# Attention output projection: how many of its eight contraction slices use the split float32r path instead of plain float32

A Trainium2 kernel in raw Bass, reviewed for correctness before it was run.

## The reference

~~~python
import numpy as np
import jax
import jax.numpy as jnp
def _softmax(x, axis=-1):
    return jax.nn.softmax(x, axis=axis)
def _gelu(x):
    return jax.nn.gelu(x, approximate=True)
def _silu(x):
    return jax.nn.silu(x)
def _sigmoid(x):
    return jax.nn.sigmoid(x)
def _layernorm(x, axis=-1, eps=1e-05):
    m = jnp.mean(x, axis=axis, keepdims=True)
    v = jnp.var(x, axis=axis, keepdims=True)
    return (x - m) / jnp.sqrt(v + eps)
def _scatter_add(tgt, idx, src, axis=0):
    return tgt.at[idx].add(src)
def _segment_sum(src, seg, n):
    return jax.ops.segment_sum(src, seg, n)
kernel_name = 'mk_audio_tower_d1_tok_audfeat512_r4_2a58a2'
def setup_inputs(seed: int=0):
    np.random.seed(seed)
    _w = jnp.asarray
    def _rec_inputs():
        import jax
        import jax.numpy as jnp
        _rk = jax.random.key(seed)
        x = -0.000392918 + 0.999932 * jax.random.normal(jax.random.fold_in(_rk, 1), (128, 750, 32), jnp.float32)
        return x
    x = _rec_inputs()
    def _L0_tok_setup():
        import jax, jax.numpy as jnp
        import numpy as np
        PATCH_LEN = 16
        STRIDE = 8
        key = jax.random.key(seed)
        k1, k2, k3 = jax.random.split(key, 3)
        B, L, F = (128, 1024, 32)
        d_model = 128
        d_in = PATCH_LEN * F
        x = jax.random.normal(k1, (B, L, F), dtype=jnp.float32)
        W = jax.random.normal(k2, (d_in, d_model), dtype=jnp.float32) / np.sqrt(d_in)
        b = jax.random.normal(k3, (d_model,), dtype=jnp.float32) / np.sqrt(d_in)
        return {'x': x, 'W': W, 'b': b}
    _L0_tok_all = _L0_tok_setup()
    _L0_tok_in = {k: v for k, v in _L0_tok_all.items() if k in ('W', 'b')}
    del _L0_tok_all
    def _L0_attn_setup():
        import jax, jax.numpy as jnp
        import numpy as np
        B, S, D, H, E = (8, 256, 128, 8, 64)
        key = jax.random.key(seed)
        k0, k1, k2, k3, k4 = jax.random.split(key, 5)
        x = jax.random.normal(k0, (B, S, D), dtype=jnp.float32)
        Wq = jax.random.normal(k1, (H, D, E), dtype=jnp.float32) * 0.05
        Wk = jax.random.normal(k2, (H, D, E), dtype=jnp.float32) * 0.05
        Wv = jax.random.normal(k3, (H, D, D), dtype=jnp.float32) * 0.05
        Wlt = jax.random.normal(k4, (H * D, D), dtype=jnp.float32) * 0.05
        return {'x': x, 'Wq': Wq, 'Wk': Wk, 'Wv': Wv, 'Wlt': Wlt}
    _L0_attn_all = _L0_attn_setup()
    _L0_attn_in = {k: v for k, v in _L0_attn_all.items() if k in ('Wq', 'Wk', 'Wv', 'Wlt')}
    del _L0_attn_all
    def _L0_ffn_setup():
        import jax, jax.numpy as jnp
        import numpy as np
        B, S, D, F, E, K = (64, 128, 128, 512, 8, 2)
        key = jax.random.key(seed)
        k0, k1, k2, k3 = jax.random.split(key, 4)
        x = jax.random.normal(k0, (B, S, D), dtype=jnp.float32)
        Wr = jax.random.normal(k1, (D, E), dtype=jnp.float32) * D ** (-0.5)
        br = jnp.zeros((E,), dtype=jnp.float32)
        W1 = jax.random.normal(k2, (E, D, F), dtype=jnp.float32) * D ** (-0.5)
        b1 = jnp.zeros((E, F), dtype=jnp.float32)
        W2 = jax.random.normal(k3, (E, F, D), dtype=jnp.float32) * F ** (-0.5)
        b2 = jnp.zeros((E, D), dtype=jnp.float32)
        return {'x': x, 'Wr': Wr, 'br': br, 'W1': W1, 'b1': b1, 'W2': W2, 'b2': b2}
    _L0_ffn_all = _L0_ffn_setup()
    _L0_ffn_in = {k: v for k, v in _L0_ffn_all.items() if k in ('Wr', 'br', 'W1', 'b1', 'W2', 'b2')}
    del _L0_ffn_all
    return {'x': x, 'L0_tok_W': _L0_tok_in['W'], 'L0_tok_b': _L0_tok_in['b'], 'L0_attn_Wq': _L0_attn_in['Wq'], 'L0_attn_Wk': _L0_attn_in['Wk'], 'L0_attn_Wv': _L0_attn_in['Wv'], 'L0_attn_Wlt': _L0_attn_in['Wlt'], 'L0_ffn_Wr': _L0_ffn_in['Wr'], 'L0_ffn_br': _L0_ffn_in['br'], 'L0_ffn_W1': _L0_ffn_in['W1'], 'L0_ffn_b1': _L0_ffn_in['b1'], 'L0_ffn_W2': _L0_ffn_in['W2'], 'L0_ffn_b2': _L0_ffn_in['b2']}
def reference(x, L0_tok_W, L0_tok_b, L0_attn_Wq, L0_attn_Wk, L0_attn_Wv, L0_attn_Wlt, L0_ffn_Wr, L0_ffn_br, L0_ffn_W1, L0_ffn_b1, L0_ffn_W2, L0_ffn_b2):
    import jax
    import jax.numpy as jnp
    def _L0_tok_ref(x, W, b):
        import jax, jax.numpy as jnp
        import numpy as np
        PATCH_LEN = 16
        STRIDE = 8
        B, L, F = x.shape
        n_patches = (L - PATCH_LEN) // STRIDE + 1
        idx = jnp.arange(n_patches)[:, None] * STRIDE + jnp.arange(PATCH_LEN)[None, :]
        patches = x[:, idx, :]
        patches = patches.reshape(B, n_patches, PATCH_LEN * F)
        return jnp.einsum('bpk,kd->bpd', patches, W) + b
    def _L0_attn_ref(x, Wq, Wk, Wv, Wlt):
        import jax, jax.numpy as jnp
        import numpy as np
        B, S, D, H, E = (8, 256, 128, 8, 64)
        b, s, d = x.shape
        h, _, e = Wq.shape
        q = jnp.einsum('bsd,hde->bhse', x, Wq)
        k = jnp.einsum('bsd,hde->bhse', x, Wk)
        v = jnp.einsum('bsd,hdf->bhsf', x, Wv)
        s_a = jnp.einsum('bhie,bhje->bhij', k, q) / e
        attn = jax.nn.softmax(s_a, axis=-1)
        ax = jnp.einsum('bhtf,bhit->bhfi', v, attn)
        a_x = ax.transpose(0, 2, 1, 3).reshape(b, d, h * s)
        a_flat = a_x.reshape(-1, h * d)
        out = a_flat @ Wlt
        return out.reshape(b, s, d)
    def _L0_ffn_ref(x, Wr, br, W1, b1, W2, b2):
        import jax, jax.numpy as jnp
        import numpy as np
        B, S, D, F, E, K = (64, 128, 128, 512, 8, 2)
        orig_shape = x.shape
        t = x.reshape(-1, orig_shape[-1])
        logits = t @ Wr + br
        gates = jax.nn.softmax(logits, axis=-1)
        top_vals, top_idx = jax.lax.top_k(gates, K)
        top_vals = top_vals / top_vals.sum(axis=-1, keepdims=True)
        onehot = jax.nn.one_hot(top_idx, E, dtype=t.dtype)
        combine = jnp.einsum('tk,tke->te', top_vals, onehot)
        out = jnp.zeros_like(t)
        for e in range(E):
            h = jax.nn.relu(t @ W1[e] + b1[e])
            y = h @ W2[e] + b2[e]
            out = out + combine[:, e:e + 1] * y
        return out.reshape(orig_shape)
    h = _L0_tok_ref(x, L0_tok_W, L0_tok_b)
    h = h + _L0_attn_ref(_layernorm(h, axis=-1), L0_attn_Wq, L0_attn_Wk, L0_attn_Wv, L0_attn_Wlt)
    h = h + _L0_ffn_ref(_layernorm(h, axis=-1), L0_ffn_Wr, L0_ffn_br, L0_ffn_W1, L0_ffn_b1, L0_ffn_W2, L0_ffn_b2)
    return h
_drawn_inputs = setup_inputs
def setup_inputs(seed=0):
    import zlib
    import numpy as np
    out = dict(_drawn_inputs(seed))
    spreads = {'L0_ffn_br': (0.0, 0.1), 'L0_ffn_b1': (0.0, 0.1), 'L0_ffn_b2': (0.0, 0.1)}
    factors = {}
    for name, (base, spread) in spreads.items():
        noise = np.random.default_rng([zlib.crc32(name.encode()), seed]).standard_normal(out[name].shape)
        drawn = base * np.exp(spread * noise) if base else spread * noise
        out[name] = jnp.asarray(drawn.astype(out[name].dtype))
    for name, factor in factors.items():
        out[name] = (out[name] * factor).astype(out[name].dtype)
    return out
~~~

## The kernel before

This version passed the check below.

Parts that the change does not touch are left out, as marked.

~~~python
from contextlib import ExitStack
import concourse.bass as bass
from concourse import mybir
ALU = mybir.AluOpType
ACT = mybir.ActivationFunctionType
F32 = mybir.dt.float32
F32R = mybir.dt.float32r
I32 = mybir.dt.int32
AX_X = mybir.AxisListType.X
P = 128
B, L, FEAT = 128, 750, 32
PATCH, STRIDE = 16, 8
S = (L - PATCH) // STRIDE + 1
D = 128
H, E = 8, 64
NE, FF = 8, 512
FC = FF // P
EPS = 1e-5
T = B * S
ROW = STRIDE * FEAT
NROW = S + 1
KC = ROW // P
GB = 4
NG = B // GB
GT = GB * S
HH = H // 2
UN = 2 * GB
WARM = 4
LAG_S, LAG_T, LAG_TK, LAG_M, LAG_V = 1, 2, 3, 4, 8
CT = 512
NCH = T // CT
RT = CT // P
NT = T // P
TURNS = 4
LAG_P = 2
HL = 6
AC = H * D // P
LW = D + NE + 1
ROWW = D + 2
TT = 512
TR = TT // P
ROOM = T + TT
TILES = 2 * T // TT + NE - 1
SPARE_ROW = NE * ROOM
SPARE = NE - 1
SORTED_ROWS = SPARE_ROW + SPARE * TT
CEIL = -(-SPARE * TR * ROWW // D)
Y_ROWS = 2 * T + (NE + SPARE) * TT
EARLY = 12
WIDE = 32
BY_TENSOR = tuple(range(3, 23, 4))
TBANKS = 4
LOWS, HIGHS = 3, 2
HT = TT // 2
STAR = 5
HALVES = 7
UNITS = T // HT
PAIRED = 2 * HALVES
FULLS = TILES - STAR - HALVES
SEGS = 2 * NE
XRING = 6
WRING = 3
W1B = 2 * FF
WB = FC * 2 * D
SETUP = 9
REST = TILES - STAR
UNROLLED = 4 * XRING
HALF_TILES = tuple(STAR + 1 + 2 * i for i in range(HALVES))
READY = 9
BY_DVE = tuple(c for c in range(NCH) if c not in BY_TENSOR)
TABLE_SET = 9
assert 2 * T % TT == 0 and T % CT == 0 and GT <= 512 and HH * S == GT and H * S * D == S * H * D
def at_least(eng, sem, value):
    if isinstance(value, int) and value <= 0:
        return
    eng.wait_ge(sem, value)
def back(g, k, lag):
    k -= lag
    while k < 0:
        g, k = g - 1, k + UN
    return g, k
def rows_of_tile(n):
    return HT // P if isinstance(n, int) and n in HALF_TILES else TR
def results_sent(n):
    if isinstance(n, int):
        return 16 * sum(rows_of_tile(m) for m in range(n % 2, n + 1, 2))
    return None
SHORT = 16 * HALVES * (TR - HT // P)
def prepared(g, k):
    return UN * (g - 1) + k - 3 if isinstance(g, int) and g < WARM else -1
def exists(g):
    return not isinstance(g, int) or 0 <= g < NG
def build(nc, x, tok_w, tok_b, wq, wk, wv, wlt, wr, br, w1, b1, w2, b2, out):
    ax_dram = nc.dram_tensor("ax_scratch", (T * H * D,), F32, kind="Internal").ap()
    h_dram = nc.dram_tensor("h_scratch", (D, T), F32, kind="Internal").ap()
    sorted_dram = nc.dram_tensor("sorted_scratch", (SORTED_ROWS, ROWW), F32, kind="Internal").ap()
    y_dram = nc.dram_tensor("y_scratch", (Y_ROWS, D), F32, kind="Internal").ap()
    h_turns = h_dram.rearrange("d (r t) -> d r t", r=RT)
    ax_in = ax_dram.rearrange("(b f h i) -> b f h i", f=D, h=H, i=S)
    ax_rows = ax_dram.rearrange("(t c) -> t c", c=H * D)
    x_rows = x.rearrange("b l f -> b (l f)")
    with ExitStack() as ctx, nc.allow_non_contiguous_dma("biases once"):
        def sb(name, shape, dt=F32, stack=ctx):
            return stack.enter_context(nc.sbuf_tensor(name, shape, dt))
        def sem(name):
            return ctx.enter_context(nc.semaphore(name))
        ident = sb("ident", [P, P])
        center = sb("center", [P, P])
        average = sb("average", [P, 1])
        ones = sb("ones", [P, P])
        turnw = sb("turnw", [D, LW])
        before, wrc = turnw[:, 0:P], turnw[:, D:LW]
        closing = ExitStack()
        ylt = sb("ylt", [P, EARLY - 8, RT, D], stack=closing)
        closing.close()
        listing = ExitStack()
        holds = sb("holds", [1, NE, UNITS], stack=listing)
        past = sb("past", [1, REST, SEGS], stack=listing)
        jumps = sb("jumps", [1, REST, SEGS], stack=listing)
        ahead = sb("ahead", [1, REST], stack=listing)
        unit = sb("unit", [1, REST], stack=listing)
        behind = sb("behind", [1, FULLS], stack=listing)
        over = sb("over", [1, FULLS], stack=listing)
        twice = sb("twice", [1, FULLS], stack=listing)
        seg_end = sb("seg_end", [1, SEGS], stack=listing)
        jump = sb("jump", [1, SEGS], stack=listing)
        units = sb("units", [1, NE], stack=listing)
        pairs = sb("pairs", [1, NE], stack=listing)
        few = sb("few", [1, 3], stack=listing)
        odd, odd_by_half, split, whole, broken, odd_from, spare_from = (
            sb(n, [1, 1], stack=listing) for n in ("odd", "odd_by_half", "split", "whole", "broken", "odd_from", "spare_from"))
        listing.close()
        wlt_h = sb("wlt_h", [P, AC, D], F32R)
        wlt_l = sb("wlt_l", [P, AC, D], F32R)
        wlt_f = sb("wlt_f", [P, AC - HL, D])
        last = ExitStack()
        ywide = sb("ywide", [P, WIDE, RT, D], stack=last)
        last.close()
        w1s = sb("w1s", [D, NE, W1B], F32R)
        loading = ExitStack()
        w2room = sb("w2room", [P, NE, WB], stack=loading)
        loading.close()
        w2s = sb("w2s", [P, NE, WB], F32R)
        w2raw, w2split = (t[:].rearrange("p e (c h d) -> p e c h d", c=FC, h=2) for t in (w2room, w2s))
        b2T = sb("b2T", [D, NE])
        wrs = sb("wrs", [D, NE])
        brs = sb("brs", [P, NE])
        before_r = sb("before_r", [P, P], F32R)
        ones_r = sb("ones_r", [P, P], F32R)
        power = sb("power", [P, GB])
        rank = sb("rank", [P, RT, NE])
        hidden = ExitStack()
        hid_h = sb("hid_h", [P, FC, TT], F32R, stack=hidden)
        hid_l = sb("hid_l", [P, FC, TT], F32R, stack=hidden)
        hidden.close()
        arow0 = sb("arow0", [P, RT, H * D])
        raw = arow0[:].rearrange("p r n -> p (r n)")
        hch0 = sb("hch0", [D, CT])
        first = ExitStack()
        tokw = sb("tokw", [P, 2 * KC, D], stack=first)
        tokb = sb("tokb", [D, 1], stack=first)
        pair_h = sb("pair_h", [D, H, D], F32R, stack=first)
        pair_l = sb("pair_l", [D, H, D], F32R, stack=first)
        wv_h = sb("wv_h", [D, H, D], F32R, stack=first)
        wv_l = sb("wv_l", [D, H, D], F32R, stack=first)
        w1last_b = sb("w1last_b", [P, NE // 2 * FF], stack=first)
        xin = sb("xin", [NROW, 2, GB, ROW], stack=first)
        xT = sb("xT", [P, KC, GB, NROW], stack=first)
        hT = sb("hT", [D, GT], stack=first)
        sixes = sb("sixes", [S, GB, 6], stack=first)
        moments = sb("moments", [S, GB, 2], stack=first)
        varA = sb("varA", [S, GB], stack=first)
        rstdA = sb("rstdA", [S, GB], stack=first)
        xcent = sb("xcent", [S, GB, D], stack=first)
        xtok = sb("xtok", [S, GB, D], stack=first)
        xnT = sb("xnT", [D, 2, GT], stack=first)
        xn_h = sb("xn_h", [D, GT], F32R, stack=first)
        xn_l = sb("xn_l", [D, GT], F32R, stack=first)
        xtok_h = sb("xtok_h", [S, 2, GB, D], F32R, stack=first)
        xtok_l = sb("xtok_l", [S, 2, GB, D], F32R, stack=first)
        z = sb("z", [D, GB, H, S], stack=first)
        peak = sb("peak", [S, 2, HH], stack=first)
        cent = sb("cent", [S, 2, HH, S], stack=first)
        expo = sb("expo", [S, 2, HH, S], stack=first)
        total = sb("total", [S, 2, HH], stack=first)
        inv = sb("inv", [S, 2, HH], stack=first)
        prob = sb("prob", [S, 2, HH, S], stack=first)
        probT_h = sb("probT_h", [S, 2, HH, S], F32R, stack=first)
        probT_l = sb("probT_l", [S, 2, HH, S], F32R, stack=first)
        mix_room = w2s[:].rearrange("p e n -> p (e n)")
        mix_h, mix_l = (mix_room[:, j * H * GT:(j + 1) * H * GT].rearrange("d (h b i) -> d h b i", h=H, b=GB)
                        for j in (0, 1))
        sb("clear", [D, 2992], stack=first)
        val = sb("val", [D, 2, GB, HH, S], stack=first)
        hP = sb("hP", [D, RT, GT // RT], stack=first)
        w1last_a = w2room[:].rearrange("p e n -> p (e n)")[:, 2 * H * GT:2 * H * GT + NE // 2 * FF]
        w1last = (w1last_a, w1last_b[:])
        wv_raw = val[:].rearrange("d a b h i -> d (a b h i)")[:, 0:H * D].rearrange("d (h f) -> d h f", h=H)
        first.close()
        h1tok = sb("h1tok", [P, NT, D])
        padi = sb("padi", [1, NE], I32)
        whosei = sb("whosei", [1, TILES], I32)
        wherei = sb("wherei", [1, TILES], I32)
        fillers = sb("fillers", [1, 2, 2])
        real = sb("real", [1, 2, 2], I32)
        second = ExitStack()
        arow = [arow0, sb("arow1", [P, RT, H * D], stack=second)]
        hch = [hch0, sb("hch1", [D, CT], stack=second)]
        aT_h = sb("aT_h", [P, TURNS, CT], F32R, stack=second)
        aT_l = sb("aT_l", [P, TURNS, CT], F32R, stack=second)
        aT_f = sb("aT_f", [P, AC - HL, CT], stack=second)
        h1 = sb("h1", [D, 2, CT], stack=second)
        square = sb("square", [P, RT, D], stack=second)
        sb("behind_tiles", [P, 1072], stack=second)
        lgraw = sb("lgraw", [P, RT, NE + 1], stack=second)
        lean = lgraw[:, :, NE]
        varB = sb("varB", [P, RT], stack=second)
        rstdB = sb("rstdB", [P, 2, RT], stack=second)
        shift = sb("shift", [P, 2, RT], stack=second)
        lg = sb("lg", [P, RT, NE], stack=second)
        eq = sb("eq", [P, RT, NE], stack=second)
        key = sb("key", [P, RT, NE], stack=second)
        one = sb("one", [P, 2, RT, NE], stack=second)
        mask_line = sb("mask_line", [P, 2 * RT, NE], F32R, stack=second)
        mask = mask_line[:, RT - 1:2 * RT - 1]
        upto = sb("upto", [P, RT, NE], F32R, stack=second)
        place = sb("place", [P, RT, NE], stack=second)
        top = sb("top", [P, 12, RT], stack=second)
        base = sb("base", [P, NE], stack=second)
        seat = sb("seat", [P, 2, RT, NE], stack=second)
        posf = sb("posf", [P, 2, RT], stack=second)
        posi = sb("posi", [P, 2, 2, RT], I32, stack=second)
        trow = sb("trow", [P, 2, 2, RT, ROWW], stack=second)
        blank = sb("blank", [P, 2, TR, ROWW], stack=second)
        spare_rows = h1tok[:, NT - CEIL:NT].rearrange("p n d -> p (n d)")[:, 0:SPARE * TR * ROWW].rearrange(
            "p (k r w) -> p k r w", k=SPARE, r=TR)
# ... lines 237 to 267 left out
        bank = [ctx.enter_context(nc.psum_tensor(f"bank{i}", [P, 512], F32))[:] for i in (0, 1)]
        pair_ps = ctx.enter_context(nc.psum_tensor("pair_ps", [P, 1024], F32))
        bank += [pair_ps[:, 0:512], pair_ps[:, 512:1024]]
        bank += [ctx.enter_context(nc.psum_tensor(f"bank{i}", [P, 512], F32))[:] for i in (4, 5, 6, 7)]
# ... lines 272 to 326 left out
        Z_FIRST = {6: 9, 7: 11}
        Z_MID = {2: 5, 3: 7, 5: 8}
        Z_THEN = {1: 4, 2: 6, 6: 10}
        NR = 25
# ... lines 331 to 539 left out
        def _(pool):
# ... lines 541 to 656 left out
            LAID = laid[0]
# ... lines 658 to 717 left out
        def _(act):
            A = nc.scalar.activation
# ... lines 720 to 809 left out
            def keep_aTh(c, j):
                m = AC * c + j
                at_least(act, aT_done, m + 1)
                at_least(act, proj_done, m - TURNS + 1)
                dst = aT_h[:, j % TURNS] if j < HL else aT_f[:, j - HL]
                A(dst, turn_ps[j % TURNS][:], ACT.Copy).then_inc(aTh_kept, 1)
            def keep_logits(c):
# ... lines 817 to 928 left out
        def _(dve):
            V = nc.vector
# ... lines 931 to 971 left out
            def split_rest(k):
# ... lines 973 to 980 left out
                if k == 2:
                    dve.wait_ge(split_lt, 1)
                    V.tensor_tensor(wlt_l[:], lt, wlt_h[:].bitcast(F32), ALU.subtract).then_inc(split_lt, 1)
                    V.tensor_copy(wlt_f[:], lt[:, HL:AC]).then_inc(split_lt, 1)
                if k == 3:
                    dve.wait_ge(ws_v, 16)
# ... lines 987 to 1130 left out
            V.tensor_copy(turnw[:, 0:D], ident[:]).then_inc(wrc_kept, 1)
            for j in range(HL):
                keep_aTl(0, j)
            first_part_over(dve)
# ... lines 1135 to 1165 left out
            CHOSEN = 16
            def chunk(c, i, q, more):
# ... lines 1168 to 1171 left out
                for j in range(AC):
                    if j == 4:
                        keep_var2(c)
                    if more and 0 < j < HL:
                        keep_aTl(c + 1, j)
                    if j == 0 and after_first:
# ... lines 1178 to 1332 left out
        def _(pe):
# ... lines 1334 to 1460 left out
            def turn_a(c, j, q):
# ... lines 1462 to 1467 left out
                if j >= TURNS:
                    at_least(pe, aTl_kept, HL * c + j - TURNS + 1)
                elif j + TURNS < HL:
                    at_least(pe, aTl_kept, HL * (c - 1) + j + TURNS + 1)
                else:
                    at_least(pe, aTh_kept, m - TURNS + 1)
# ... lines 1474 to 1476 left out
            def project(c, j):
# ... lines 1478 to 1480 left out
                at_least(pe, aTh_kept, m + 1)
                if j >= HL:
                    mm(proj_ps[:], wlt_f[:, j - HL], aT_f[:, j - HL], start=False, stop=j == AC - 1).then_inc(proj_done, 1)
                    return
                at_least(pe, aTl_kept, HL * c + j + 1)
                three(proj_ps[:], wlt_h[:, j], wlt_l[:, j], aT_h[:, j % TURNS], aT_l[:, j % TURNS],
                      j == 0, False).then_inc(proj_done, 1)
# ... lines 1488 to 1613 left out
_INS = ['x', 'L0_tok_W', 'L0_tok_b', 'L0_attn_Wq', 'L0_attn_Wk', 'L0_attn_Wv', 'L0_attn_Wlt', 'L0_ffn_Wr',
        'L0_ffn_br', 'L0_ffn_W1', 'L0_ffn_b1', 'L0_ffn_W2', 'L0_ffn_b2']
def kernel(**inputs):
# ... lines 1617 to 1622 left out
    for name in _INS:
        a = _np.ascontiguousarray(inputs[name])
        arrays[f"in_{name}_dram"] = a
        args.append(nc.dram_tensor(f"in_{name}_dram", a.shape, _mybir.dt.from_np(a.dtype), kind="ExternalInput").ap())
    args.append(nc.dram_tensor("out_0_dram", (T, D), F32, kind="ExternalOutput").ap())
# ... lines 1628 to 1631 left out
~~~

## The change

The projection by `Wlt` contracts H*D = 1024 rows in AC = 8 slices of 128. The first HL slices are split into a high and a low float32r part and multiplied by `three`; the remaining slices run as single float32 matmuls from `wlt_f` and `aT_f`. Raising HL from 6 to 7 moves one more slice onto the split path, changing the balance between TensorE time and the low-part work on VectorE. `wlt_f` and `aT_f` shrink to one slice each, and the semaphore targets, which are written in terms of HL, follow.

~~~diff
--- before.py
+++ after.py
@@ -32,9 +32,9 @@
 RT = CT // P
 NT = T // P
 TURNS = 4
 LAG_P = 2
-HL = 6
+HL = 7
 AC = H * D // P
 LW = D + NE + 1
 ROWW = D + 2
 TT = 512
~~~

## The check

The check is the build for the chip, then a run in the instruction-level simulator with its race detector on. The run must end, and the outputs must be finite and agree with the reference within bounds. The ways it can end:

A. it passes
B. a data race: two accesses to the same memory (SBUF, PSUM or DRAM) that nothing orders, a PSUM bank conflict among them
C. a semaphore race: a wait that different increments can meet, or an increment or clear that is not ordered with a wait and can change what the wait sees
D. deadlock or hang: instructions wait on each other for ever, whether the build finds the cycle, the simulator stops, or the run times out
E. NaN or inf turns up in an output or on the way
F. wrong values: finite, but they differ from the reference by more than the check allows
G. a read of memory that was never written or still holds another tile's data, or an access out of bounds
H. the build refuses the kernel: no space, an operand or instruction that the hardware rules do not allow, or a check of the builder such as low-precision accumulation
I. the chip stops the program with an error

## The review, before the run

**Semaphores of the turning pipeline.**
- `turn_a`: for j = 4..7 it waits for `HL*c + j - 3`, the low parts of slices 0..3. These all exist.
- For j = 0, 1, 2, `j + TURNS < HL` now holds, so it waits for `7(c-1)+5..7`, the low parts of slices 4..6.
- For j = 3 it waits for `aTh_kept >= 8c`, which covers slice 7 of the previous chunk. Each of the four turn banks is released by its real last reader.
- `keep_aTh` waits for `proj_done >= m-3`. Slot 2 of `aT_h` now alternates between j = 2 and j = 6, four projections apart, so this is safe. `aT_f[0]` is reused eight projections apart, also safe.
- Per chunk, `keep_aTl` runs through `range(HL)` or `0 < j < HL`, and `project` waits for `HL*c + j + 1`, at most 7c+7. The counts agree.
- No cycle is visible: low part 6 needs turn 6 (low part 2) and high slot 2 (projection 2).

**Shapes and numerics.** `lt[:, HL:AC]` into `wlt_f` and the index `j - HL` both have extent 1. Six slices already use the three-product split, so a seventh should not move the error noticeably.

**SBUF layout.** HL also sizes `wlt_f` and `aT_f`. The kernel overlays memory by closing an ExitStack and allocating again at the same address, so each overlay must be checked in bytes per partition.

- `closing`: `ylt` is 4·4·128·4 = 8192 B, the size of `wlt_h` + `wlt_l`. Safe.
- `last`: `ywide` is 65536 B, exactly `w1s` + `w2s`. Safe. `hidden` over `arow0` is 16384 B against 16384 B. Safe.
- `listing` starts where `wlt_h` starts:
  - `holds` is 8·46·4 = 1472 B. `past` and `jumps` are 48·16·4 = 3072 B each. `ahead` and `unit` are 192 B each. That makes 8000 B.
  - `behind`, `over` and `twice` are 164 B each, then `seg_end` and `jump` 64 B each, `units` and `pairs` 32 B each, `few` 12 B, and seven scalars of 4 B.
  - The total is 8724 B packed, or 9024 B if each tensor is rounded to 32 B.
  - The room before `w1s` was 4096 + 4096 + 1024 = 9216 B, so it fitted. With HL = 7, `wlt_f` is 512 B and the room is 8704 B.

The listing no longer fits under either packing. With 32-byte rounding, `units`, `pairs`, `few` and the scalars from `odd` to `spare_from` land on the first 320 B of `w1s`, partition 0. Those bytes are row d = 0 of expert 0's first W1 columns. Packed, the last five scalars still land there.

`w1s` is live by then: it was split earlier and the expert tiles read it as weights. The listing tables cover only `REST = TILES - STAR` tiles, which suggests that the first STAR = 5 tiles run while the list is being made. A wait put there for tile indices would not cover TensorE reading expert 0's weights in those early tiles, if they use expert 0 and TensorE reads `w1s` directly. The Trainium skill's architecture page says that engines run in parallel and are ordered only by semaphores. If the early read were ordered after the list, the weights would still be corrupted and the values wrong.

**Second layout doubt.** From `arow1` through `behind_tiles` the `second` stack took 49344 B, which equals six row tiles of 2080 B plus 18·2048 B. The pad looks sized so that `lgraw` and all after it lie behind the tile-phase buffers. `aT_f` loses 2048 B, so `lgraw` through `posi` and the first 64 B of `trow` slide into that region. The tile-phase allocations are not shown, so this is likely but unproven.

**First against second.** `h1` now starts about 256 B past `probT_l`, still inside `clear`. `trow` and `blank` lie over `val` and `hP`, as before. No new hazard is visible.

**Least trust:** the `listing` stack against the smaller `wlt_f`, with `w1s` directly behind it.

Chances: A 7%, B 67%, C 1%, D 3%, E 2%, F 16%, G 2%, H 1%, I 1%.

Forecast: B.

## The result

The version read memory that it had not written, or went out of bounds.

~~~text
RuntimeError: Attempt to read data for sbuf tensor x_both (id: 131) accessed memory that's potentially conflicting with
  - h1 (line 104, 
~~~

## The repair

A later version passed the same check. Against the failing version:

~~~diff
--- before.py
+++ after.py
@@ -127,18 +127,19 @@
         units = sb("units", [1, NE], stack=listing)
         pairs = sb("pairs", [1, NE], stack=listing)
         few = sb("few", [1, 3], stack=listing)
         odd, odd_by_half, split, whole, broken, odd_from, spare_from = (
             sb(n, [1, 1], stack=listing) for n in ("odd", "odd_by_half", "split", "whole", "broken", "odd_from", "spare_from"))
         listing.close()
         wlt_h = sb("wlt_h", [P, AC, D], F32R)
         wlt_l = sb("wlt_l", [P, AC, D], F32R)
         wlt_f = sb("wlt_f", [P, AC - HL, D])
+        sb("beside_weights", [P, D])
         last = ExitStack()
         ywide = sb("ywide", [P, WIDE, RT, D], stack=last)
         last.close()
         w1s = sb("w1s", [D, NE, W1B], F32R)
         loading = ExitStack()
         w2room = sb("w2room", [P, NE, WB], stack=loading)
         loading.close()
         w2s = sb("w2s", [P, NE, WB], F32R)
         w2raw, w2split = (t[:].rearrange("p e (c h d) -> p e c h d", c=FC, h=2) for t in (w2room, w2s))
@@ -203,18 +204,19 @@
         wherei = sb("wherei", [1, TILES], I32)
         fillers = sb("fillers", [1, 2, 2])
         real = sb("real", [1, 2, 2], I32)
         second = ExitStack()
         arow = [arow0, sb("arow1", [P, RT, H * D], stack=second)]
         hch = [hch0, sb("hch1", [D, CT], stack=second)]
         aT_h = sb("aT_h", [P, TURNS, CT], F32R, stack=second)
         aT_l = sb("aT_l", [P, TURNS, CT], F32R, stack=second)
         aT_f = sb("aT_f", [P, AC - HL, CT], stack=second)
+        sb("beside_tiles", [P, CT], stack=second)
         h1 = sb("h1", [D, 2, CT], stack=second)
         square = sb("square", [P, RT, D], stack=second)
         sb("behind_tiles", [P, 1072], stack=second)
         lgraw = sb("lgraw", [P, RT, NE + 1], stack=second)
         lean = lgraw[:, :, NE]
         varB = sb("varB", [P, RT], stack=second)
         rstdB = sb("rstdB", [P, 2, RT], stack=second)
         shift = sb("shift", [P, 2, RT], stack=second)
         lg = sb("lg", [P, RT, NE], stack=second)
~~~

## Which parts matter

Each of these was run through the same check:

- only the part of the repair at lines 136 to 136 (from `last = ExitStack()`) of the failing version: read memory that it had not written, or went out of bounds, as before
- only the part of the repair at lines 212 to 212 (from `h1 = sb("h1", [D, 2, CT], stack=second)`) of the failing version: read memory that it had not written, or went out of bounds ("RuntimeError: Attempt to read data for sbuf tensor w1s (id: 36) accessed memory that's potentially conflicting with /   - units (line 104, ")

## Why

`HL = 7` leaves the arithmetic of the projection intact. It does harm because HL also sizes two SBUF tensors, `wlt_f` and `aT_f`, both `AC - HL` slices long. Other tensors are laid out by hand against their sizes, by closing an ExitStack and allocating again over the same addresses. Both tensors go from two slices to one, and each breaks one overlay.

**`aT_f`, which gives the printed message.** Byte offsets per partition from the start of the `second` stack are:
- `arow1` 16384, `hch1` 2048, `aT_h` 8192 and `aT_l` 8192, in total 34816.
- `aT_f` was 4096 and is now 2048.

So `h1` moved from [38912, 43008) to [36864, 40960). `square`, the pad `behind_tiles` and `lgraw` moved down by 2048 with it. `x_both` is allocated in lines left out.

The simulator refused a read of `x_both` because bytes it covers were held by `h1`, the first tensor in a list that the printed message cuts off. The same layout with `h1` 2048 B higher had passed. The bytes `h1` newly took, [36864, 38912), belonged to the second `aT_f` slice, so they are the likely place, but the message gives no address. The `line 104` in it is the `return` inside the helper `sb`, so it locates nothing.

**`wlt_f`, which the run of a part brings out.** The `listing` tensors start where `wlt_h` starts. If each is rounded up to 32 B, the sizes are:
- `holds` 1472, `past` and `jumps` 3072 each, `ahead` and `unit` 192 each;
- `behind`, `over` and `twice` 192 each;
- `seg_end` and `jump` 64 each.

That sums to 8704, so `units` begins at 8704 and the list ends at 9024. The room before `w1s` is `wlt_h` + `wlt_l` + `wlt_f`. It was 4096 + 4096 + 1024 = 9216 and is now 8704. `units` is therefore the first listing tensor that lands on `w1s`, in partition 0, expert 0. With only the pad at `h1` applied, the tool names `w1s` and, first in a list that is cut off, `units`. Packed tightly, `units` would end at 8652 and miss `w1s`, so the message also supports the rounding.

**The repair.**
- `sb("beside_tiles", [P, CT], stack=second)` adds 2048 B and puts `h1` and all after it in that stack back at their old offsets. With this line alone the `x_both` complaint is no longer the one reported, and the `w1s` and `units` complaint is.
- `sb("beside_weights", [P, D])` adds 512 B, brings the room back to 9216 and lets the list end at 9024. With this line alone the kernel still fails in the same class.

Both lines are needed, and together they pass. They cure the fault rather than silence the check, because the list again ends before `w1s` and `h1` is back at the offset that had passed. They also hand back all the SBUF that the smaller tensors had freed. No semaphore, wait or matmul changes in the repair, so the HL-dependent counts were not the fault.

**Not settled.**
- Where `x_both` lies, and whether `h1` wrote those bytes before or after `x_both` was loaded.
- Which waits order the two phases.
- Whether `lgraw` and the tensors behind it would also have collided.

## On a chip

Probably real harm, since both overlays share actual SBUF addresses: listing values in the first bytes of `w1s` would replace weights of expert 0 in partition 0, and `h1` data written over an already loaded `x_both` would replace its contents, giving wrong results without an error. This rests on the address arithmetic from the code and the simulator's messages. No chip run is shown, and the hidden order of writes decides how much is damaged.

## The review in hindsight

The review located one cause exactly and the other in part, and chose another letter. Its byte counts for `listing` (room 9216 down to 8704, list end 9024 with rounding, `units` the first tensor over) match the later message about `w1s` and `units` exactly.

The choice of B rested on "A wait put there for tile indices would not cover TensorE reading expert 0's weights". That assumed the race detector would speak first and left G at 2%. Once two tensors are shown to hold the same bytes, a read of bytes still held by another tensor is a direct outcome, and the check lists it as a class of its own.

The order of the two doubts was also reversed. The run stopped on the `second` stack, which the review called "likely but unproven". There it followed only the tensors behind the pad: "`lgraw` through `posi` and the first 64 B of `trow` slide into that region". The tensor named was `h1`, which stands directly after `aT_f` and moves by the same 2048 B. The review checked `h1` against `first` only ("still inside `clear`"). That a tensor may safely share one part of a region does not make it safe 2048 B lower. `x_both` itself stands in lines left out.

## What to carry to other kernels

When a constant that splits work also sizes tensors, follow every allocation after those tensors. In a layout overlaid by hand a tensor that shrinks can break a kernel as surely as one that grows. For each overlay, add up bytes per partition with the allocator's rounding, compare the end with the next live tensor, and recheck tensors that were already overlaid but have moved. Expect several independent breaks from one constant: here each pad alone still failed and only both passed.
